# A change to a kernel

A Trainium2 kernel in Tile. Each change is traced through the code before it is run; then its result is given, and at the end why.

## The inputs

The reference program's inputs, by name, type and shape:

~~~text
x: float32 [8, 64, 128, 128]
L0_conv_w: float32 [64, 64, 3, 3]
L0_conv_b: float32 [64]
L1_conv_coef: float32 [64, 8]
L1_conv_scale_base: float32 [64]
L1_conv_scale_sp: float32 [64]
L1_conv_bias: float32 [64]
L2_conv_dw_w: float32 [256, 1, 3, 3]
L2_conv_dw_b: float32 [256]
L2_conv_pw_w: float32 [256, 256, 1, 1]
L2_conv_pw_b: float32 [256]
L2_conv_cv_w: float32 [256, 256, 3, 3]
L2_conv_cv_b: float32 [256]
L3_conv_embed_weight: float32 [512, 64]
~~~

## The kernel

This version passes the check below. Parts that the changes do not touch are left out, as marked.

~~~python
from collections import defaultdict, deque
from contextlib import ExitStack
from itertools import chain, count
import numpy as np
import concourse.bacc as bacc
import concourse.bass as bass
import concourse.tile as tile
from concourse import mybir
from concourse.bass_utils import run_bass_kernel_spmd
from concourse.masks import make_identity
F32 = mybir.dt.float32
U32 = mybir.dt.uint32
AF = mybir.ActivationFunctionType
ALU = mybir.AluOpType
ET = mybir.EngineType
AX = mybir.AxisListType
PSUM = bass.MemoryType.PSUM
P = 128
C = 64
H = W = 128
R = 16
NCH = H // R
RA = 32
HW2 = H // 2
NE = 512
# ... lines 26 to 28 left out
NB = 8
FAR = 3.0e38
NG = 4
M = 16
OG = C // M
NCH_0 = H // RA
NP = NCH_0 * OG
PADDED = (RA + 2) * (W + 2)
# ... lines 37 to 86 left out
class Net:
# ... lines 88 to 93 left out
        self.out_dram = out.rearrange("(n two) c h w -> n (two c) (h w)", two=2)
# ... lines 95 to 105 left out
    def setup(self, w0, b0, coef, sbase, ssp, bias1, dw_w, dw_b, pw_w, pw_b, cv_w, cv_b, embed):
# ... lines 107 to 110 left out
        self.pair = pair = ct([P, P], "pair")
        nc.gpsimd.memset(pair, 0.5)
        for base, mult, step in ((0, 1, -2), (1, -1, 2)):
# ... lines 114 to 127 left out
        self.per_image = ct([P, 2], "per_image")
# ... lines 129 to 153 left out
        with tc.tile_pool(name="setup", bufs=1) as sp, tc.tile_pool(name="setup_ps", bufs=2, space=PSUM) as pp:
# ... lines 155 to 158 left out
            with nc.allow_non_contiguous_dma("weights, once"):
                for i in range(2):
                    rows = slice(i * C, (i + 1) * C)
# ... lines 162 to 193 left out
            with nc.allow_non_contiguous_dma("weights, once"):
                for i in range(2):
                    rows = slice(i * C, (i + 1) * C)
# ... lines 197 to 218 left out
            for k in range(2):
                for p in range(5):
                    for h in range(2):
                        rows = slice(h * C, (h + 1) * C)
# ... lines 223 to 227 left out
            for i in range(2):
                rows = slice(i * C, (i + 1) * C)
# ... lines 230 to 234 left out
            for ab in range(2):
                for pos in range(4):
                    for kk in range(2):
                        half = 0.5 * HAAR[2 * ab + kk][pos]
                        rows = slice(kk * C, (kk + 1) * C)
# ... lines 240 to 247 left out
            with nc.allow_non_contiguous_dma("weights, once"):
                for i in range(2):
                    rows = slice(i * C, (i + 1) * C)
                    nc.sync.dma_start(out=self.dww[rows], in_=dw_w.rearrange("(c k) one kh kw -> c k (one kh kw)", k=4))
                    nc.sync.dma_start(out=self.dwb[rows], in_=dw_b.rearrange("(c k) -> c k", k=4))
                for ab in range(2):
                    for kk in range(2):
                        k = 2 * ab + kk
                        rows = slice(kk * C, (kk + 1) * C)
                        nc.sync.dma_start(out=pwn[rows, ab, :], in_=pwv[k])
                        nc.sync.dma_start(out=cvn[rows, ab, :, :], in_=cvv[k])
                        for n, b in enumerate((pw_b, cv_b)):
                            bv = b.rearrange("(c k one) -> k c one", k=4, one=1)
                            nc.sync.dma_start(out=b2[rows, n, ab : ab + 1], in_=bv[k])
# ... lines 262 to 272 left out
            for k in range(4):
# ... lines 274 to 277 left out
                for n in range(5):
                    taps = slice(2 * n, min(2 * n + 2, 9))
# ... lines 280 to 288 left out
            for k in range(4):
# ... lines 290 to 294 left out
                nc.vector.tensor_tensor(u[:, :, 2], u[:, :, 1], g[1], ALU.subtract)
                nc.vector.tensor_tensor(u[:, :, 1], u[:, :, 1], g[1], ALU.add)
                nc.vector.tensor_scalar(u[:, :, 1:3], u[:, :, 1:3], 0.5, None, ALU.mult)
# ... lines 298 to 327 left out
            nc.vector.tensor_tensor(esq, emb[0:C, 0], emb[0:C, 0], ALU.mult)
# ... lines 329 to 333 left out
            self.best = ct([P, NB, 8], "best")
            nc.gpsimd.memset(self.best, -FAR)
    def edge(self):
        nc = self.nc
        G = R // 2
# ... lines 339 to 343 left out
        for t in range(9):
            nc.vector.tensor_scalar(one[:, t : t + 1], iota, float(t), -1.0, ALU.is_equal, ALU.mult)
        self.edge_c = ct([P, G, 2], "edge_c")
        self.edge_r = [ct([P, HW2], f"edge_r{n}") for n in range(2)]
        for n in range(2):
# ... lines 349 to 355 left out
            nc.vector.tensor_tensor(self.edge_r[n][:, 0:1], sums[:, 1:2], one[:, row[0] : row[0] + 1], ALU.subtract)
            nc.vector.tensor_tensor(self.edge_r[n][:, HW2 - 1 : HW2], sums[:, 1:2], one[:, row[2] : row[2] + 1], ALU.subtract)
        self.edge_cm = ct([P, G], "edge_cm")
        nc.vector.tensor_scalar(self.edge_cm, self.edge_c[:, :, 1], -1.0, None, ALU.mult)
        self.edge_rm = [ct([P, HW2 // 2], f"edge_rm{n}") for n in range(2)]
        for n in range(2):
            nc.vector.tensor_scalar(self.edge_rm[n], self.edge_r[n][:, 1:HW2:2], -1.0, None, ALU.mult)
    def load(self, j):
        t = self.xpool.tile([P, R, W], F32, name=f"x_{j}", tag="x")
        self.nc.sync.dma_start(out=t.rearrange("p r w -> p (r w)"), in_=self.x0_last[:, j * R * W : (j + 1) * R * W])
        return t
    def raw_norm(self, pair, mr):
        stats = self.stats_tile("later")
        with self.tc.tile_pool(name="raw", bufs=2) as pool:
            for j in range(NCH):
                t = pool.tile([P, R * W], F32, name="raw")
                self.nc.sync.dma_start(out=t, in_=self.x_dram[pair][:, j * R * W : (j + 1) * R * W])
# ... lines 373 to 375 left out
        with self.tc.tile_pool(name="raw_ps", bufs=1, space=PSUM) as pp:
            yield from self.group_norm_steps(stats, mr, pp)
    def mr_tile(self):
        return self.small.tile([P, 2], F32, name="mr", tag="mr", bufs=8)
    def stats_tile(self, of, bufs=1):
        return self.small.tile([P, NCH * 4, 6], F32, name=f"stats_{of}", tag=f"stats_{of}", bufs=bufs)
# ... lines 382 to 390 left out
    def group_norm(self, stats, by_tile=False):
        with self.tc.tile_pool(name="gn_ps", bufs=1, space=PSUM) as pp:
            mr = self.mr_tile()
            for _ in self.group_norm_steps(stats, mr, pp, by_tile):
                pass
        return mr
    def group_norm_steps(self, stats, mr, pp, by_tile=False, tag="gn"):
# ... lines 398 to 406 left out
        if by_tile:
            own = sm.tile([P, OG, NG, 2], F32, name="own", tag="own", bufs=1)
            nc.vector.memset(own, 0.0)
            for o in range(OG):
                n = NCH * 4 // OG
                mo = sm.tile([P, 2], F32, name="mo", tag="mo")
                nc.vector.bn_aggr(mo, stats[:, n * o : n * (o + 1), :].rearrange("p n s -> p (n s)"))
                for g in range(NG):
                    rows = slice(2 * M * g, 2 * M * (g + 1))
                    nc.vector.tensor_copy(own[rows, o, g], mo[rows])
# ... lines 417 to 429 left out
        pm = product(self.pair, total)
        yield
        nc.vector.tensor_scalar(mr[:, 0:1], pm[:, 0:1], 1.0 / parts, None, ALU.mult)
        nc.vector.tensor_scalar(dv, mv[:, :, 0], mr[:, 0:1], None, ALU.subtract)
        nc.vector.tensor_tensor(dv, dv, dv, ALU.mult)
# ... lines 435 to 438 left out
        pv = product(self.pair, total)
        yield
        ve = sm.tile([P, 1], F32, name="ve", tag="ve")
        nc.vector.tensor_scalar(ve, pv[:, 0:1], 1.0 / parts, GN_EPS, ALU.mult, ALU.add)
        nc.gpsimd.tensor_tensor(mr[:, 1:2], ve, self.mhalf, ALU.pow)
        yield
    def normalize(self, out, in_, mr, rows=slice(0, P)):
        self.nc.vector.tensor_scalar(out, in_, mr[rows, 0:1], mr[rows, 1:2], ALU.subtract, ALU.mult)
    def load_chunk(self, pair, j, buf):
# ... lines 448 to 455 left out
        lo, hi, at = self.chunk_rows(xp, j)
        nc.sync.dma_start(out=at, in_=self.x_dram[pair][:, lo * W : hi * W].rearrange("p (r w) -> p r w", w=W))
        return xp
    def chunk_rows(self, xp, j):
        lo, hi = max(j * RA - 1, 0), min((j + 1) * RA + 1, H)
        return lo, hi, xp[:, lo - j * RA + 1 : hi - j * RA + 1, 1 : W + 1]
    def pad_first(self, mr):
        at = self.chunk_rows(self.x0.rearrange("p (r w) -> p r w", w=W + 2), 0)[2]
        self.normalize(at, at, mr)
    def layer0(self, pairs, mrs, stats, policy, totals, counts, steps):
        nc, tc = self.nc, self.tc
        NL = 2 * NG * NT
        bufs, merge_free, after, behind_1, behind_2, early = policy
# ... lines 469 to 471 left out
        with ExitStack() as ctx:
            bp = ctx.enter_context(tc.tile_pool(name="l0_bufs", bufs=1))
            sp = ctx.enter_context(tc.tile_pool(name="l0", bufs=1))
            pp = ctx.enter_context(tc.tile_pool(name="l0_ps", bufs=1, space=PSUM))
            ctx.enter_context(tc.manual_schedule(engines={ET.PE, ET.Activation, ET.DVE, ET.Pool}))
            number = count()
            free = [(0.0, next(number), bp.tile([P, RA * W], F32, name=f"buf{n}")) for n in range(bufs)]
            free.append((0.0, next(number), bp.tile([P, PADDED], F32, name="wide")))
            waiting, held, xps, pss, sums, sxs, sts, ys, lins, xr = [], {}, {}, {}, {}, {}, {}, {}, {}, []
            def banks(p):
                return pp.tile([P, 2, NE], F32, name=f"ps{p % 2}", tag=f"ps{p % 2}")
            def is_wide(buf):
                return buf.shape[1] == PADDED
            def release(at, buf):
                if waiting and is_wide(buf):
                    j = waiting.pop()
# ... lines 488 to 490 left out
                else:
                    free.append((at, next(number), buf))
            def load(j):
                waiting.append(j)
# ... lines 495 to 499 left out
            def pad(j):
                at = self.chunk_rows(xps[j], j % NCH_0)[2]
                self.normalize(at, at, mrs[pairs[0] + j // NCH_0])
# ... lines 503 to 510 left out
            def sum_channels(j, h):
                ps = sums[j, h] = banks(OG * j + 1)[:, h % 2, 0 : 3 * (W + 2)]
                for q, r, n in sum_rows(h):
                    nc.tensor.matmul(ps[2 * M * q : 2 * M * (q + 1), 0 : n * (W + 2)], self.negsum, xps[j][:, r : r + n, :], start=True, stop=True)
            def take_sums(j, h):
                t = sp.tile([P, 3 * (W + 2)], F32, name="sx")
                for q, r, n in sum_rows(h):
                    if n == 3 and q == 0:
                        last = [q for q, r, n in sum_rows(h) if n == 3][-1]
                        nc.scalar.copy(t[0 : 2 * M * (last + 1)], sums[j, h][0 : 2 * M * (last + 1)])
                    elif n < 3:
                        at = slice(2 * M * q, 2 * M * (q + 1))
# ... lines 523 to 525 left out
            def shift(j, t):
# ... lines 527 to 536 left out
            def linear(p):
                for q in range(2):
                    nc.tensor.matmul(pss[p][:, q, :], lins[p], sts[p // OG][:, q].rearrange("p r w -> p (r w)"), start=False, stop=False)
            def relu(p):
                ys[p] = sp.tile([P, 2, NE], F32, name="y")
                n = TOTALS.index(n_abs[p])
                nc.scalar.activation(ys[p], pss[p], AF.Relu, bias=self.b0[:, n, p % OG : p % OG + 1], scale=-1.0)
            def by_tile(dram, p):
                j, o = divmod(p % NP, OG)
                for g in range(NG):
                    for i in range(2):
                        d = dram[i * C + M * o : i * C + M * (o + 1), j * RA * W : (j + 1) * RA * W]
                        yield slice(2 * M * g + M * i, 2 * M * g + M * (i + 1)), d.rearrange("m (q g n) -> m q g n", q=2, g=NG)[:, :, g, :]
            def residual(p, n):
# ... lines 551 to 554 left out
                if n == 0:
                    xr.append(free.pop()[2][:, 0 : 2 * NE].rearrange("p (q n) -> p q n", q=2))
                nc.sync.dma_start(out=xr[0][at], in_=d)
            def finish(p):
                pair = pairs[p // NP]
# ... lines 560 to 562 left out
                if pair not in stats:
                    stats[pair] = self.stats_tile("first", 2)
                self.tile_stats(stats[pair], NCH * 4 // OG * o + 2 * j, ys[p].rearrange("p q n -> p (q n)"))
                for at, d in by_tile(self.x0_of[pair % 2], p):
# ... lines 567 to 570 left out
            def at(taps, f, *a):
                chores.append((taps, len(chores), f, a))
            for p in range(n_passes):
                begin, j = TAPS * p, p // OG
                if p % OG == 0:
# ... lines 576 to 581 left out
                    for t in range(FIRST_MAX, 9):
                        at(begin + 52 + 2 * t, shift, j, t)
# ... lines 584 to 606 left out
            done, at_pass = 0, {"ACT": 0, "DVE": 0}
# ... lines 608 to 611 left out
            def open_pass(p, engine):
                other = "DVE" if engine == "ACT" else "ACT"
# ... lines 614 to 618 left out
                left[p] = {"ACT": deque(), "DVE": deque()}
                for m in range(M):
                    k = n // M + (m < n % M)
                    left[p]["ACT"].append(deque((m, t) for t in range(k)))
                    left[p]["DVE"].append(deque((m, t) for t in range(k, 9)))
            def work(engine):
                p = at_pass[engine]
                while True:
# ... lines 627 to 637 left out
                    if p % OG == 0 and j - 1 in held and min(at_pass.values()) >= OG * j:
                        release(max(clock["ACT"], clock["DVE"]) + LATENCY, held.pop(j - 1))
# ... lines 640 to 643 left out
            def maxima(p, ts, narrow=False):
# ... lines 645 to 647 left out
                clock["DVE"] = max(clock["DVE"], since) + MAX
# ... lines 649 to 652 left out
            while done < TAPS * n_passes or chores:
# ... lines 654 to 662 left out
                if ready:
                    first = min(ready, key=lambda tile: tile[0])
                    starts["PE"] = max(clock["PE"], first[0])
                for engine in ("DVE", "ACT"):
# ... lines 667 to 670 left out
                if engine == "PE":
                    made.remove(first)
                    _, p, m, kind, span, buf, ab, other = first
                    clock["PE"] = starts["PE"] + SUM
                    if done % TAPS == 0:
                        pss[p] = banks(p)
                    sel = self.sel if kind == "A" else self.sel2
                    for q in range(2):
                        for g in range(NG):
                            rhs = ab[:, RA // 2 * q + 4 * g : RA // 2 * q + 4 * g + 4, :]
                            to = pss[p][2 * M * g : 2 * M * (g + 1), q, :]
                            nc.tensor.matmul(to, sel[:, M - 1 - m : 3 * M - 1 - m], rhs, start=(done % TAPS == 0), stop=((done + span) % TAPS == 0))
                    done += span
                    for b in (buf, other):
                        if b is not None:
                            release(clock["PE"] + LATENCY, b)
                    continue
                p, ts = work(engine)
                if engine == "ACT":
# ... lines 690 to 693 left out
                    nc.scalar.activation(ab, tap(p // OG, t), AF.Abs, bias=w[:, t : t + 1], scale=-1.0)
                    clock["ACT"] = max(clock["ACT"], since) + ABS
                    made.append((clock["ACT"] + LATENCY, p, m, "A", 1, buf, ab, None))
                    continue
                start = max(starts["DVE"], 0.0)
                behind = clock["PE"] - start + SUM * sum(1 for tile in made if tile[0] < start + FUSED)
                to_come = TAPS * (p + 1) - done
                if len(ts) >= 2 and len(free) >= merge_free and merges <= start + 2 * MAX and to_come > 24:
# ... lines 702 to 705 left out
                    merges = max(merges, clock["DVE"]) + MERGE
                    force = behind > after
                    made.append((merges + (SETTLED if force else UNSETTLED), p, m, "M", 2, buf, ab, other))
# ... lines 709 to 714 left out
                while ts and span <= fuse:
                    _, t = ts.popleft()
                    nc.vector.scalar_tensor_tensor(ab, tap(p // OG, t), w[:, t : t + 1], ab, ALU.max, ALU.add)
                    clock["DVE"] += FUSED
                    span += 1
                    force = False
                made.append((clock["DVE"] + LATENCY, p, m, "D", span, buf, ab, None))
    def layer1(self, mr, stats):
        nc, tc = self.nc, self.tc
        N = R * W // 2
        images = [slice(i * C, (i + 1) * C) for i in range(2)]
        with ExitStack() as ctx:
            sp = ctx.enter_context(tc.tile_pool(name="l1", bufs=2))
            xdp = ctx.enter_context(tc.tile_pool(name="l1_xd", bufs=3))
            cp = ctx.enter_context(tc.tile_pool(name="l1_c", bufs=1))
            pp = ctx.enter_context(tc.tile_pool(name="l1_ps", bufs=2, space=PSUM))
            def unit(n):
                return self.x[n // 2][:, n % 2 * R // 2 : (n % 2 + 1) * R // 2, :].rearrange("p r w -> p (r w)")
            def twice(n):
# ... lines 734 to 737 left out
                if n % 2 == 0:
                    self.x.append(self.load(n // 2))
# ... lines 740 to 747 left out
            nc.vector.tensor_copy(sb[:, 0:1], mr[:, 1:2])
            nc.vector.tensor_scalar(sb[:, 1:2], mr[:, 0:1], mr[:, 1:2], -1.0, ALU.mult, ALU.mult)
            zb = cp.tile([P, 2, 2], F32, name="zb")
            for i in range(2):
                pm = pp.tile([P, 2, 512], F32, name="pm", tag="pa")
                nc.tensor.matmul(pm[:, 0, 0:2], of_image[:, i, :], sb, start=True, stop=True)
                nc.vector.tensor_scalar(zb[:, i, :], pm[:, 0, 0:2], 2.5, None, ALU.mult)
            def end(n, pa, pb):
                xv = unit(n)
                u = sp.tile([P, N], F32, name="u", bufs=1)
                nc.vector.scalar_tensor_tensor(u, xv, mr[:, 0:1], pb.rearrange("p q n -> p (q n)"), ALU.is_ge, ALU.mult)
# ... lines 759 to 764 left out
            for n in range(2 * NCH):
# ... lines 766 to 771 left out
                for i in range(2):
                    z = work(f"z{i}")
                    nc.scalar.activation(z, xds[n][:, i, :], AF.Abs, bias=zb[:, i, 1:2], scale=zb[:, i, 0:1])
                    zs.append(z)
                for p in range(NQ // 2):
                    cubes, ws = [], []
                    for i in range(2):
# ... lines 779 to 781 left out
                        if on_act:
                            nc.scalar.activation(r, zs[i], AF.Relu, bias=kn, scale=-1.0)
                        else:
                            nc.vector.tensor_scalar(r, zs[i], kn, kn, ALU.min, ALU.subtract)
                        nc.scalar.activation(r3, r, AF.Square)
                        nc.vector.tensor_tensor(r3, r3, r, ALU.mult)
                        cubes.append(r3)
                        ws.append(p + 3 if on_act else p)
                    if p == 0:
                        sl = work("sl")
                        nc.scalar.activation(sl, xv, AF.Silu, bias=sb[:, 1:2], scale=sb[:, 0:1])
                    for q in range(2):
                        cols = slice(q * 512, (q + 1) * 512)
                        for k, to in enumerate((pa, pb)):
                            for i in range(2):
                                stop = k == 1 and p == NQ // 2 - 1
                                nc.tensor.matmul(to[images[i], q, :], dspl[:, k, ws[i], :], cubes[i][:, cols], start=(p == 0), stop=stop)
                        if p == 1:
                            nc.tensor.matmul(pa[:, q, :], dbase, sl[:, cols], start=False, stop=False)
# ... lines 801 to 803 left out
                if n + 3 < 2 * NCH:
                    xds.append(twice(n + 3))
            end(*late)
    def layer2(self, mr, stats):
        nc, tc = self.nc, self.tc
        S = HW2
        G = R // 2
        taps = [(di, dj, dj * 3 + di) for di in range(3) for dj in range(3)]
        images = [slice(i * C, (i + 1) * C) for i in range(2)]
        with ExitStack() as ctx:
            sp = ctx.enter_context(tc.tile_pool(name="l2", bufs=1))
            pp = ctx.enter_context(tc.tile_pool(name="l2_ps", bufs=3, space=PSUM))
            pi = ctx.enter_context(tc.tile_pool(name="l2_pi", bufs=2, space=PSUM))
            dws = sp.tile([P, 4, 9], F32, name="dws")
            nc.vector.tensor_scalar(dws, self.dww, mr[:, 1:2], 0.5, ALU.mult, ALU.mult)
            m4 = sp.tile([P, 1], F32, name="m4")
            nc.vector.tensor_scalar(m4, mr[:, 0:1], -4.0, None, ALU.mult)
# ... lines 821 to 826 left out
            inner = slice(1, S + 1)
            def transform(j):
# ... lines 829 to 831 left out
                for n, lo, hi in ((j, 4 if j else 0, R), (j + 1, 0, 4)):
                    if n == NCH:
                        nc.vector.memset(sub[:, :, row, inner], 0.0)
                        continue
                    xv = self.x[n][:, lo:hi]
                    s, d = (sp.tile([P, R, S], F32, name=name)[:, 0 : hi - lo] for name in ("hs", "hd"))
                    nc.vector.tensor_tensor(s, xv[:, :, 0:W:2], xv[:, :, 1:W:2], ALU.add)
                    nc.vector.tensor_tensor(d, xv[:, :, 0:W:2], xv[:, :, 1:W:2], ALU.subtract)
                    out = [sub[:, k, row : row + (hi - lo) // 2, inner] for k in range(4)]
                    nc.vector.scalar_tensor_tensor(out[0], s[:, 0 : hi - lo : 2], m4, s[:, 1 : hi - lo : 2], ALU.add, ALU.add)
                    nc.vector.tensor_tensor(out[1], s[:, 0 : hi - lo : 2], s[:, 1 : hi - lo : 2], ALU.subtract)
                    nc.vector.tensor_tensor(out[2], d[:, 0 : hi - lo : 2], d[:, 1 : hi - lo : 2], ALU.add)
                    nc.vector.tensor_tensor(out[3], d[:, 0 : hi - lo : 2], d[:, 1 : hi - lo : 2], ALU.subtract)
                    row += (hi - lo) // 2
            def depthwise(j):
# ... lines 847 to 849 left out
                if j == NCH - 1:
                    nc.gpsimd.memset(t[:, :, G + 1, inner], 0.0)
                at, n_rows = (1, G + 1) if j == 0 else (2, G - 1 if j == NCH - 1 else G)
                for k in range(4):
                    out = t[:, k, at : at + n_rows, inner]
                    for n, (di, dj, w) in enumerate(taps):
                        v = sub[:, k, at - 1 + di : at - 1 + di + n_rows, dj : dj + S]
                        wt = dws[:, k, w : w + 1]
                        if n == 0:
                            nc.scalar.activation(out, v, AF.Identity, bias=self.dwb[:, k : k + 1], scale=wt)
                        else:
                            nc.vector.scalar_tensor_tensor(out, v, wt, out, ALU.mult, ALU.add)
                d = [t[:, :, :, n : n + S - 1 : 2] for n in range(4)]
                v = sp.tile([P, 4, 4, G + 2, S // 2], F32, name="v", bufs=2)
                nc.vector.tensor_tensor(v[:, :, 0], d[0], d[2], ALU.subtract)
                nc.vector.tensor_tensor(v[:, :, 1], d[1], d[2], ALU.add)
                nc.vector.tensor_tensor(v[:, :, 2], d[2], d[1], ALU.subtract)
                nc.vector.tensor_tensor(v[:, :, 3], d[1], d[3], ALU.subtract)
                return v
            def convolve(j, v, oab):
                ms = []
                sides = {0: (slice(0, G), 0, self.edge_c[:, :, 0]), 3: (slice(0, G), S // 2 - 1, self.edge_cm)}
                for m in range(4):
                    if m % 2 == 0:
                        pair = pp.tile([P, 2, 2, G, S // 2], F32, name="m")
                    ps = pair[:, :, m % 2]
                    u2 = sp.tile([P, 4, 3, P], F32, name="u2", tag="u2", bufs=4)
                    nc.sync.dma_start(out=u2, in_=self.u2_dram[:, oab, m])
                    for k in range(4):
                        for di in range(3):
                            for i, rows in enumerate(images):
                                nc.tensor.matmul(ps[:, i], u2[rows, k, di, :], v[rows, k, m, di : di + G, :], start=(k == 0 and di == 0), stop=(k == 3 and di == 2))
                            if k == 0 and di == 0 and m in sides:
                                ends = [sides[m]]
                                for n, at in ((0, 0), (NCH - 1, G - 1)):
                                    if j == n:
                                        e = self.edge_rm[at > 0] if m else self.edge_r[at > 0][:, 0:S:2]
                                        ends.append((at, slice(0, S // 2), e))
                                for r, c, e in ends:
                                    for i, rows in enumerate(images):
                                        nc.tensor.matmul(ps[:, i, r, c], self.gam[rows, oab, :], e[rows], start=False, stop=False)
                    ms.append(ps)
                g = sp.tile([P, 2, G, S], F32, name="g", tag="g", bufs=4)
                m1, a, b = (sp.tile([P, 2, G, S // 2], F32, name=n) for n in ("m1", "ma", "mb"))
                nc.scalar.copy(m1, ms[1])
                nc.vector.tensor_tensor(a, ms[2], m1, ALU.add)
                nc.vector.tensor_tensor(b, m1, ms[2], ALU.subtract)
                nc.vector.tensor_tensor(g[:, :, :, 0:S:2], ms[0], a, ALU.add)
                nc.vector.tensor_tensor(g[:, :, :, 1:S:2], b, ms[3], ALU.subtract)
                g1 = g.rearrange("p i r c -> p (i r c)")
                nc.scalar.activation(g1, g1, AF.Gelu, bias=self.b2c[:, oab : oab + 1])
                return g
            def inverse(j, gs):
                xv = self.x[j].rearrange("p (r a) (w b) -> p r a w b", a=2, b=2)
                for pos in range(4):
                    py = pi.tile([P, G, S], F32, name="py")
                    for ab in range(2):
                        for i, rows in enumerate(images):
                            nc.tensor.matmul(py[rows], self.idwt[:, ab, pos, :], gs[ab][:, i], start=(ab == 0), stop=(ab == 1))
                    v = xv[:, :, pos // 2, :, pos % 2]
                    nc.vector.tensor_tensor(v, v, py, ALU.add)
                self.chunk_stats(stats, j)
            transform(0)
            dw = depthwise(0)
            late = None
            for j in range(NCH):
                done = dw
                if j + 1 < NCH:
                    transform(j + 1)
                    dw = depthwise(j + 1)
                gs = [convolve(j, done, 0)]
                if late is not None:
                    inverse(*late)
# ... lines 923 to 964 stand in the diff
                        in_=self.embed,
                        in_offset=bass.IndirectOffsetOnAxis(ap=ix[:, 0:1], axis=0),
                    )
            def add(j, r):
                q = pq.tile([P, 4, W], F32, name="q", tag="q")
                for n in range(4):
# ... lines 971 to 987 stand in the diff
        for n in range(steps):
            for f, *a in events.pop(n, ()):
                self.spend(".".join(f.__qualname__.split(".")[1::2]))
                f(*a)
            yield
        assert not events, sorted(events)
    def layer1_beside(self, pair, stats_in, stats, steps):
        nc, tc = self.nc, self.tc
        N, EACH = R * W // 2, 10
        images = [slice(i * C, (i + 1) * C) for i in range(2)]
        x_in = self.x0_of[pair % 2]
        events = defaultdict(list)
        def at(step, f, *a):
            events[step].append((f, *a))
        with ExitStack() as ctx:
            sp = ctx.enter_context(tc.tile_pool(name="b1", bufs=1))
            pp = ctx.enter_context(tc.tile_pool(name="b1_ps", bufs=1, space=PSUM))
            l1w = sp.tile([P, L1W], F32, name="l1w")
            nc.sync.dma_start(out=l1w, in_=self.l1w_dram)
            dspl = l1w[:, 0 : 10 * C].rearrange("p (k n c) -> p k n c", k=2, n=5)
            dbase, of_image = l1w[:, 10 * C : 12 * C], l1w[:, 12 * C :].rearrange("p (i n) -> p i n", i=2)
            mr = self.mr_tile()
            norm = self.group_norm_steps(stats_in, mr, pp, by_tile=True, tag="pa")
            sb = sp.tile([P, 2], F32, name="sb")
            zb = sp.tile([P, 2, 2], F32, name="zb")
            zs, xs, rs, cubes, sls, pas, pbs, us = {}, {}, {}, {}, {}, {}, {}, {}
            def scales():
                nc.vector.tensor_copy(sb[:, 0:1], mr[:, 1:2])
                nc.vector.tensor_scalar(sb[:, 1:2], mr[:, 0:1], mr[:, 1:2], -1.0, ALU.mult, ALU.mult)
            def of_both(i):
                pm = pas["pm", i] = pp.tile([P, 2], F32, name="pm", tag="pb" if i else "pa")
                nc.tensor.matmul(pm, of_image[:, i, :], sb, start=True, stop=True)
            def take_both(i):
                nc.vector.tensor_scalar(zb[:, i, :], pas.pop(("pm", i)), 2.5, None, ALU.mult)
            def load(n, i):
                t = zs[n, i] = sp.tile([P, N], F32, name="z", bufs=3)
                for h in range(2):
                    nc.sync.dma_start(out=t[images[h]], in_=x_in[images[i], n * N : (n + 1) * N])
            def load_x(n):
                xs[n] = sp.tile([P, N], F32, name="x1", bufs=2)
                nc.sync.dma_start(out=xs[n], in_=x_in[:, n * N : (n + 1) * N])
            def magnitude(n, i):
                nc.scalar.activation(zs[n, i], zs[n, i], AF.Abs, bias=zb[:, i, 1:2], scale=zb[:, i, 0:1])
            def ramp_on_act(n, p, i):
                rs[n, p, i] = sp.tile([P, N], F32, name="r", bufs=2)
                nc.scalar.activation(rs[n, p, i], zs[n, i], AF.Relu, bias=self.knots[:, p : p + 1], scale=-1.0)
            def ramp(n, p, i):
                kn = self.knots[:, p : p + 1]
                rs[n, p, i] = sp.tile([P, N], F32, name="r", bufs=2)
                nc.vector.tensor_scalar(rs[n, p, i], zs[n, i], kn, kn, ALU.min, ALU.subtract)
            def square(n, p, i):
                cubes[n, p, i] = sp.tile([P, N], F32, name="r3", bufs=3)
                nc.scalar.activation(cubes[n, p, i], rs[n, p, i], AF.Square)
            def cube(n, p, i):
                t = cubes[n, p, i]
                nc.vector.tensor_tensor(t, t, rs.pop((n, p, i)), ALU.mult)
            def silu(n):
                sls[n] = sp.tile([P, N], F32, name="sl", tag="sl")
                nc.scalar.activation(sls[n], xs[n], AF.Silu, bias=sb[:, 1:2], scale=sb[:, 0:1])
            def products(n, p):
# ... lines 1048 to 1050 left out
                ts = [cubes.pop((n, p, i)) for i in range(2)]
                for q in range(2):
                    cols = slice(q * 512, (q + 1) * 512)
                    for k, to in enumerate((pas[n], pbs[n])):
                        for i in range(2):
                            nc.tensor.matmul(to[images[i], q, :], dspl[:, k, ws[i], :], ts[i][:, cols], start=(p == 0), stop=(p == NQ // 2 - 1))
            def base(n):
                sl = sls.pop(n)
                for q in range(2):
                    nc.tensor.matmul(pas[n][:, q, :], dbase, sl[:, q * 512 : (q + 1) * 512], start=False, stop=False)
            def right(n):
                us[n] = sp.tile([P, N], F32, name="u", tag="sl")
                nc.vector.scalar_tensor_tensor(us[n], xs[n], mr[:, 0:1], pbs.pop(n).rearrange("p q n -> p (q n)"), ALU.is_ge, ALU.mult)
            def total(n):
                u, t = us.pop(n), xs.pop(n)
                nc.vector.scalar_tensor_tensor(u, pas.pop(n).rearrange("p q n -> p (q n)"), self.bias1, u, ALU.add, ALU.add)
# ... lines 1067 to 1075 left out
            for n in range(2 * NCH):
# ... lines 1077 to 1093 left out
    def layer2_beside(self, stats_in, stats, steps):
        nc, tc = self.nc, self.tc
        S, G = HW2, R // 2
        LEAD, EACH = 28, 50
        taps = [(di, dj, dj * 3 + di) for di in range(3) for dj in range(3)]
        images = [slice(i * C, (i + 1) * C) for i in range(2)]
        events = defaultdict(list)
        def at(step, f, *a):
            events[step].append((f, *a))
        with ExitStack() as ctx:
            sp = ctx.enter_context(tc.tile_pool(name="b2", bufs=1))
            pp = ctx.enter_context(tc.tile_pool(name="b2_ps", bufs=1, space=PSUM))
            pi = ctx.enter_context(tc.tile_pool(name="b2_pi", bufs=2, space=PSUM))
            mr = self.mr_tile()
            norm = self.group_norm_steps(stats_in, mr, pi, tag="py")
            dws = sp.tile([P, 4, 9], F32, name="dws")
            m4 = sp.tile([P, 1], F32, name="m4")
            def scales():
                nc.vector.tensor_scalar(dws, self.dww, mr[:, 1:2], 0.5, ALU.mult, ALU.mult)
                nc.vector.tensor_scalar(m4, mr[:, 0:1], -4.0, None, ALU.mult)
# ... lines 1114 to 1119 left out
            inner = slice(1, S + 1)
            xins, pss, gs, pys, w2s, xas = {}, {}, {}, {}, {}, {}
            def load(j, h, lo, hi):
                t = xins[j, h] = sp.tile([P, G // 2, W], F32, name="xin")
                nc.sync.dma_start(out=t[:, 0 : hi - lo], in_=self.x_of[1][:, lo * W : hi * W].rearrange("p (r w) -> p r w", w=W))
            def halo(j):
                nc.vector.tensor_copy(sub[:, :, 1:3, inner], sub[:, :, G + 1 : G + 3, inner])
                if j == NCH - 1:
                    nc.vector.memset(sub[:, :, G + 1, inner], 0.0)
            def columns(j, h, n):
# ... lines 1130 to 1133 left out
                nc.vector.tensor_tensor(d[:, 0:n], d[:, 0:n], t[:, 0:n, 1:W:2], ALU.subtract)
            def rows(j, h, n, row):
                s, d = xins.pop((j, h))
                out = [sub[:, k, row : row + n // 2, inner] for k in range(4)]
                nc.vector.scalar_tensor_tensor(out[0], s[:, 0:n:2], m4, s[:, 1:n:2], ALU.add, ALU.add)
                nc.vector.tensor_tensor(out[1], s[:, 0:n:2], s[:, 1:n:2], ALU.subtract)
                nc.vector.tensor_tensor(out[2], d[:, 0:n:2], d[:, 1:n:2], ALU.add)
                nc.vector.tensor_tensor(out[3], d[:, 0:n:2], d[:, 1:n:2], ALU.subtract)
            def depthwise(j, n):
                k, (di, dj, w) = n // 9, taps[n % 9]
                at, n_rows = (1, G + 1) if j == 0 else (2, G - 1 if j == NCH - 1 else G)
# ... lines 1145 to 1147 left out
                if n % 9 == 0:
                    nc.vector.tensor_scalar(out, v, wt, self.dwb[:, k : k + 1], ALU.mult, ALU.add)
                else:
                    nc.vector.scalar_tensor_tensor(out, v, wt, out, ALU.mult, ALU.add)
            def border(j):
                if j > 0:
                    nc.vector.tensor_copy(dws_of[j % 2][:, :, 0:2, inner], dws_of[(j - 1) % 2][:, :, G : G + 2, inner])
                if j == NCH - 1:
# ... lines 1156 to 1159 left out
            def products(j, oab, n):
                k, part = n // 3, n % 3
                weights = w2s.pop((j, oab, n))
                first = k == 0 and part == 0
                if first:
                    pss[j, oab] = pp.tile([P, 2, G, S], F32, name="cv")
                ps = pss[j, oab]
                for n in range(3 * part, 3 * part + 3):
                    di, dj, w = taps[n]
                    for i, r in enumerate(images):
                        v = dws_of[j % 2][r, k, di : di + G, dj : dj + S]
                        nc.tensor.matmul(ps[:, i], weights[r, w // 3, :], v, start=(k == 0 and n == 0), stop=(k == 3 and n == 8))
                if first:
                    ends = [(slice(0, G), slice(0, S, S - 1), self.edge_c)]
                    if j == 0:
                        ends.append((0, slice(0, S), self.edge_r[0]))
                    if j == NCH - 1:
                        ends.append((G - 1, slice(0, S), self.edge_r[1]))
                    for r, c, e in ends:
                        for i, rs in enumerate(images):
                            nc.tensor.matmul(ps[:, i, r, c], self.gam[rs, oab, :], e[rs], start=False, stop=False)
            def gelu(j, oab):
                g = gs[j, oab] = sp.tile([P, 2, G, S], F32, name=f"g{oab}")
                nc.scalar.activation(g.rearrange("p i r c -> p (i r c)"), pss.pop((j, oab)).rearrange("p i r c -> p (i r c)"), AF.Gelu, bias=self.b2c[:, oab : oab + 1])
            def rows_of(dram, j, a):
                return dram[:, j * R * W : (j + 1) * R * W].rearrange("p (r a w) -> p r a w", a=2, w=W)[:, :, a]
# ... lines 1186 to 1188 left out
            def inverse(j, pos):
                py = pys[j, pos] = pi.tile([P, G, S], F32, name="py", tag="py")
                for ab in range(2):
                    for i, r in enumerate(images):
                        nc.tensor.matmul(py[r], self.idwt[:, ab, pos, :], gs[j, ab][:, i], start=(ab == 0), stop=(ab == 1))
            def add(j, pos):
                v = xas[j, pos // 2][:, :, pos % 2 : W : 2]
                nc.vector.tensor_tensor(v, v, pys.pop((j, pos)), ALU.add)
            def store(j, a):
                t = xas.pop((j, a))
# ... lines 1199 to 1203 left out
            for j in range(NCH + 1):
                b, each = (7, LEAD) if j == 0 else (7 + LEAD + EACH * (j - 1), EACH)
                if j < NCH:
                    lo, row = (2 * G * j + 4, 3) if j else (0, 1)
                    hi = min(2 * G * (j + 1) + 4, H)
                    for h, s in enumerate((-4, -1, 1, 4) if j else range(5)):
                        to = min(lo + G // 2, hi)
                        if lo == to:
                            continue
                        at(max(b + s - 3, 0), load, j, h, lo, to)
                        at(b + s + 1, columns, j, h, to - lo)
                        if h == 0 and j > 0:
                            at(b + s + 2, halo, j)
                        at(b + s + 2, rows, j, h, to - lo, row)
                        row += (to - lo) // 2
                        lo = to
# ... lines 1220 to 1239 left out
    def layer3_beside(self, stats, pair, steps):
        nc, tc = self.nc, self.tc
        EACH, G = 23, R // 2
        events = defaultdict(list)
        def at(step, f, *a):
            events[step].append((f, *a))
        with ExitStack() as ctx:
            sp = ctx.enter_context(tc.tile_pool(name="b3", bufs=2))
            pd = ctx.enter_context(tc.tile_pool(name="b3_pd", bufs=3, space=PSUM))
            pq = ctx.enter_context(tc.tile_pool(name="b3_pq", bufs=1, space=PSUM))
            mr = self.mr_tile()
            norm = self.group_norm_steps(stats, mr, pq)
            xs, xns, sqs, pxs, xsqs, rows, qs = {}, {}, {}, {}, {}, {}, {}
# ... lines 1253 to 1257 left out
            def normalize(j):
                xns[j] = sp.tile([P, G, W], F32, name="xn")
                self.normalize(xns[j], xs[j], mr)
            def square(j):
                sqs[j] = sp.tile([P, G, W], F32, name="sq", bufs=1)
                nc.scalar.activation(sqs[j], xns[j], AF.Square)
            def sum_squares(j):
                px = pxs[j] = pq.tile([P, 2 * G], F32, name="px", tag="gn")
                for r in range(G):
                    nc.tensor.matmul(px[:, 2 * r : 2 * r + 2], sqs[j][:, r, :], self.per_image, start=True, stop=True)
            def take_squares(j):
                xsqs[j] = sp.tile([P, 2 * G], F32, name="xsq")
                nc.vector.tensor_scalar(xsqs[j], pxs.pop(j), 0.5, None, ALU.mult)
            def products(j, r):
                for img in range(2):
                    at = slice(img * C, (img + 1) * C)
                    n = 2 * r + img
                    ps = pd.tile([P, NE], F32, name="pd")
                    nc.tensor.matmul(ps, xns[j][at, r, :], emb[at, 0], start=True, stop=True)
                    t = sp.tile([P, NE], F32, name="t")
                    nc.scalar.activation(t, emb[:, 1], AF.Identity, bias=xsqs[j][:, n : n + 1])
                    rows[j, n] = ps, t
            def nearest(j, r):
                g = rows[j, r, "g"] = sp.tile([P, 2, C], F32, name="g", bufs=7)
                for img in range(2):
                    n = 2 * r + img
                    ps, t = rows.pop((j, n))
                    nd = sp.tile([P, NE], F32, name="nd")
                    mx = self.best[:, n % NB, :]
                    nc.vector.tensor_tensor_reduce(nd, ps, t, 1.0, -FAR, ALU.subtract, ALU.max, mx[:, 0:1])
                    ix = sp.tile([P, 8], U32, name="ix", bufs=4)
                    nc.vector.max_index(ix, mx, nd)
                    nc.gpsimd.indirect_dma_start(
                        out=g[:, img, :],
                        out_offset=None,
                        in_=self.embed,
                        in_offset=bass.IndirectOffsetOnAxis(ap=ix[:, 0:1], axis=0),
                    )
            def transpose(j, h):
                qs[j, h] = pq.tile([P, 4, W], F32, name="q", tag="gn")
                for n in range(4):
                    g = rows.pop((j, 4 * h + n, "g"))
                    nc.tensor.transpose(qs[j, h][:, n, :], g.rearrange("p i c -> p (i c)"), self.ident)
            def add(j, h):
                v = xs[j][:, 4 * h : 4 * h + 4, :]
                nc.vector.tensor_tensor(v, v, qs.pop((j, h)), ALU.add)
            def store(j):
                cols = slice(j * G * W, (j + 1) * G * W)
                nc.sync.dma_start(out=self.out_dram[pair][:, cols], in_=xs.pop(j).rearrange("p r w -> p (r w)"))
            for n in range(7):
                at(n, next, norm)
            for j in range(2 * NCH):
                b = 17 + EACH * j
                at(b - 14, load, j)
                at(b - 10, normalize, j)
                at(b - 9, square, j)
                at(b - 4, sum_squares, j)
                at(b - 2, take_squares, j)
                for r in range(G):
                    at(b + EACH * r // G, products, j, r)
                    at(b + EACH * r // G + 1, nearest, j, r)
                for h in range(G // 4):
                    at(b + EACH * h // 2 + 16, transpose, j, h)
                    at(b + EACH * h // 2 + 17, add, j, h)
                at(b + EACH // 2 + 19, store, j)
            yield from self.spread_out(events, steps)
    def run(self):
        tc = self.tc
        last = self.n_pairs - 1
        mrs = {0: self.mr0}
        stats = {}
        def raw(pair):
            mrs[pair] = self.mr_tile()
            return self.raw_norm(pair, mrs[pair])
        def beside():
            for pair in range(last):
                later = self.stats_tile("later")
                yield from self.layer1_beside(pair, stats.pop(pair), later, STEPS[0])
                between = self.stats_tile("between")
                yield from self.layer2_beside(later, between, STEPS[1])
                if pair + 2 <= last:
                    yield from self.padded(raw(pair + 2), STEPS[2])
                yield from self.layer3_beside(between, pair, STEPS[3])
        self.layer0([0], mrs, stats, ALONE, ABS_ALONE, [0] * (NP - 2) + [STEPS[2], 1], self.padded(raw(1), STEPS[2]))
        counts = []
        for pair in range(1, last + 1):
            total = sum(STEPS) + (1 - STEPS[2] if pair == last else 0)
            lead = 0 if pair == 1 else 20
            counts += [(total + lead) * (k + 1) // NP - (total + lead) * k // NP - (lead if k == 0 else 0) for k in range(NP)]
        self.layer0(range(1, last + 1), mrs, stats, BESIDE, ABS_BESIDE, counts, beside())
        self.first.close()
        self.x0_last = self.x0_of[last % 2]
        with tc.tile_pool(name="x", bufs=NCH) as self.xpool:
            later = self.stats_tile("later")
# ... lines 1352 to 1358 stand in the diff
            yield
        assert next(steps, self) is self
_INS = [
    "x",
    "L0_conv_w",
    "L0_conv_b",
    "L1_conv_coef",
    "L1_conv_scale_base",
    "L1_conv_scale_sp",
    "L1_conv_bias",
    "L2_conv_dw_w",
    "L2_conv_dw_b",
    "L2_conv_pw_w",
    "L2_conv_pw_b",
    "L2_conv_cv_w",
    "L2_conv_cv_b",
    "L3_conv_embed_weight",
]
def kernel(**inputs):
    nc = bacc.Bacc("TRN2", target_bir_lowering=False, num_devices=1, dynamic_dma_scratch_size=4096)
    arrays, args = {}, []
    for name in _INS:
        a = np.ascontiguousarray(inputs[name])
        arrays[f"in_{name}"] = a
        args.append(nc.dram_tensor(f"in_{name}", a.shape, mybir.dt.from_np(a.dtype), kind="ExternalInput").ap())
    shape = arrays["in_x"].shape
    args.append(nc.dram_tensor("out_0", shape, F32, kind="ExternalOutput").ap())
    with tile.TileContext(nc) as tc, ExitStack() as ctx:
        Net(ctx, tc, *args).run()
    r = run_bass_kernel_spmd(nc, [arrays], core_ids=[0])
    return r.results[0]["out_0"]
~~~

## The check

Each version is built for the chip and then run in the instruction-level simulator with its race detector on. The run must end, and the outputs must be finite and agree with the reference within bounds. A version can fail by a data race, a semaphore race, a deadlock, NaN or inf, wrong values, a read of memory that it has not written, or a refusal by the build. The simulator fills memory that was never written with NaN and refuses most reads of bytes that still belong to an earlier tile. Tile gives a tile its slot at its first write; tiles of one tag take their slots in the order in which the code first writes them, while other ready work may be reordered; a deadlock over slots is found when the kernel is built.

## Change 1, to the kernel above

~~~diff
--- before.py
+++ after.py
@@ -923,42 +923,59 @@
                 gs.append(convolve(j, done, 1))
                 late = (j, gs)
             inverse(*late)
-    def layer3(self, mr, pair):
+    def layer3(self, stats_in, pair):
         nc, tc = self.nc, self.tc
-        LATE = 6
+        LATE = 12
+        engines = {ET.PE, ET.Activation, ET.DVE, ET.Pool}
         with ExitStack() as ctx:
             sp = ctx.enter_context(tc.tile_pool(name="l3", bufs=2))
             tp = ctx.enter_context(tc.tile_pool(name="l3_tok", bufs=4))
-            pd = ctx.enter_context(tc.tile_pool(name="l3_pd", bufs=4, space=PSUM))
-            pq = ctx.enter_context(tc.tile_pool(name="l3_pq", bufs=2, space=PSUM))
-            xns, pxs, xsqs, gs = {}, {}, {}, {}
+            ctx.enter_context(tc.manual_schedule(engines=engines))
             emb = sp.tile([P, 2, NE], F32, name="emb", bufs=1)
             nc.sync.dma_start(out=emb, in_=self.emb_dram)
-            def prepare(j):
-                xns[j] = sp.tile([P, R, W], F32, name="xn")
-                self.normalize(xns[j], self.x[j], mr)
-                sq = sp.tile([P, R, W], F32, name="sq")
-                nc.scalar.activation(sq, xns[j], AF.Square)
-                px = pxs[j] = pq.tile([P, 2 * R], F32, name="px", tag="px")
-                for r in range(R):
-                    nc.tensor.matmul(px[:, 2 * r : 2 * r + 2], sq[:, r, :], self.per_image, start=True, stop=True)
-            def take_squares(j):
-                xsqs[j] = sp.tile([P, 2 * R], F32, name="xsq")
-                nc.vector.tensor_scalar(xsqs[j], pxs.pop(j), 0.5, None, ALU.mult)
+            mr = self.group_norm(stats_in)
+            pd = ctx.enter_context(tc.tile_pool(name="l3_pd", bufs=5, space=PSUM))
+            px_pool = ctx.enter_context(tc.tile_pool(name="l3_px", bufs=1, space=PSUM))
+            pq = ctx.enter_context(tc.tile_pool(name="l3_pq", bufs=2, space=PSUM))
+            shift = sp.tile([P, 1], F32, name="shift", bufs=1)
+            nc.vector.tensor_scalar(shift, mr[:, 0:1], mr[:, 1:2], -1.0, ALU.mult, ALU.mult)
+            xns, sqs, pxs, xsqs, gs = {}, {}, {}, {}, {}
+            def prepare(j, a):
+                if a == 0:
+                    xns[j] = sp.tile([P, R, W], F32, name="xn")
+                    sqs[j] = sp.tile([P, R, W], F32, name="sq")
+                rows = slice(a, a + 4)
+                nc.scalar.activation(xns[j][:, rows], self.x[j][:, rows], AF.Identity, bias=shift, scale=mr[:, 1:2])
+                nc.scalar.activation(sqs[j][:, rows], xns[j][:, rows], AF.Square)
+            def squares(j, lo, hi):
+                if lo == 0:
+                    pxs[j] = px_pool.tile([P, 2 * R], F32, name="px")
+                for r in range(lo, hi):
+                    nc.tensor.matmul(pxs[j][:, 2 * r : 2 * r + 2], sqs[j][:, r, :], self.per_image, start=True, stop=True)
+            def take_squares(j, lo, hi):
+                if lo == 0:
+                    xsqs[j] = sp.tile([P, 2 * R], F32, name="xsq")
+                nc.vector.tensor_scalar(xsqs[j][:, 2 * lo : 2 * hi], pxs[j][:, 2 * lo : 2 * hi], 0.5, None, ALU.mult)
             def nearest(j, r):
                 g = gs[j, r] = tp.tile([P, 2, C], F32, name="g", bufs=LATE + 6)
+                nds, pss = [], []
                 for img in range(2):
                     rows = slice(img * C, (img + 1) * C)
-                    n = 2 * r + img
                     ps = pd.tile([P, NE], F32, name="ps")
                     nc.tensor.matmul(ps, xns[j][rows, r, :], emb[rows, 0], start=True, stop=True)
+                    pss.append(ps)
+                for img in range(2):
+                    n = 2 * r + img
                     t = tp.tile([P, NE], F32, name="t")
                     nc.scalar.activation(t, emb[:, 1], AF.Identity, bias=xsqs[j][:, n : n + 1])
                     nd = tp.tile([P, NE], F32, name="nd")
+                    nds.append(nd)
                     mx = self.best[:, n % NB, :]
-                    nc.vector.tensor_tensor_reduce(nd, ps, t, 1.0, -FAR, ALU.subtract, ALU.max, mx[:, 0:1])
+                    nc.vector.tensor_tensor_reduce(nd, pss[img], t, 1.0, -FAR, ALU.subtract, ALU.max, mx[:, 0:1])
+                for img in range(2):
+                    n = 2 * r + img
                     ix = tp.tile([P, 8], U32, name="ix", bufs=8)
-                    nc.vector.max_index(ix, mx, nd)
+                    nc.vector.max_index(ix, self.best[:, n % NB, :], nds[img])
                     nc.gpsimd.indirect_dma_start(
                         out=g[:, img, :],
                         out_offset=None,
@@ -971,17 +988,29 @@
                     nc.tensor.transpose(q[:, n, :], gs.pop((j, r + n)).rearrange("p i c -> p (i c)"), self.ident)
                 v = self.x[j][:, r : r + 4, :]
                 nc.vector.tensor_tensor(v, v, q, ALU.add)
-                if r + 4 == R:
-                    cols = slice(j * R * W, (j + 1) * R * W)
-                    nc.sync.dma_start(out=self.out_dram[pair][:, cols], in_=self.x[j].rearrange("p r w -> p (r w)"))
-            prepare(0)
-            take_squares(0)
+                cols = slice((j * R + r) * W, (j * R + r + 4) * W)
+                nc.sync.dma_start(out=self.out_dram[pair][:, cols], in_=v.rearrange("p r w -> p (r w)"))
+            prepare(0, 0)
+            squares(0, 0, 4)
+            take_squares(0, 0, 4)
+            prepare(0, 4)
             for n in range(NCH * R + LATE):
                 j, r = divmod(n, R)
-                if j + 1 < NCH and r in (6, 12):
-                    (prepare if r == 6 else take_squares)(j + 1)
+                if j == 0 and r in (1, 5, 9):
+                    squares(0, r + 3, r + 7)
+                    take_squares(0, r + 3, r + 7)
+                    if r < 9:
+                        prepare(0, r + 7)
                 if j < NCH:
                     nearest(j, r)
+                if j + 1 < NCH:
+                    if r % 3 == 0 and r < 12:
+                        prepare(j + 1, r // 3 * 4)
+                    if r % 3 != 1 and 2 <= r <= 12:
+                        a = (r - 2) // 3 * 4 + (r - 2) % 3 * 2
+                        squares(j + 1, a, a + 2)
+                    if r == 14:
+                        take_squares(j + 1, 0, R)
                 if n >= LATE + 3 and (n - LATE - 3) % 4 == 0:
                     add(*divmod(n - LATE - 3, R))
     def spread_out(self, events, steps):
@@ -1352,7 +1381,7 @@
             self.layer1(self.group_norm(stats.pop(last), by_tile=True), later)
             between = self.stats_tile("between")
             self.layer2(self.group_norm(later), between)
-            self.layer3(self.group_norm(between), last)
+            self.layer3(between, last)
     def padded(self, steps, n):
         for _ in range(n):
             next(steps, None)
~~~

### Trace

1. The diff, hunk by hunk.
- Hunk 1, head: `layer3` takes `stats_in`; `LATE` 6 to 12; `manual_schedule` on PE, ACT, DVE, Pool; `group_norm` (pool `gn_ps`) moves inside; `l3_pd` 4 to 5 bufs; new pool `l3_px`, 1 buf; new tile `shift`.
- Hunk 1, helpers: `prepare` writes `xn` and `sq` four rows at a time on ACT; `squares` and `take_squares` take row ranges of `px`, `xsq`; `nearest` becomes three loops; tag `g` 12 to 18 bufs.
- Hunk 2: the store goes out per four rows; new prologue; new schedule for chunk 0 and chunk j+1.
- Hunk 3: `run` passes `between` in place of `mr`.

2. PSUM banks. `ps` is [P, 512] fp32, one bank, 5 bufs: 5. `px` is [P, 32] fp32, 128 B padded to a bank: 1. `q` is [P, 4, 128] fp32, 2048 B, 2 bufs: 2. The total is 8 of 8, as before (4 + 2 + 2). Does `gn_ps` make a ninth? `mr = self.group_norm(stats_in)` stands above the three PSUM pools, and its `with` block has ended when it returns. No other PSUM pool appears in the printed lines of `run` at this point.

3. SBUF per partition. `x`: 8 × 8192 = 65536 B. `l3`: `emb` 4096, `xn` 16384, `sq` 16384, `xsq` 256, `shift` tiny. `l3_tok`: `g` 18 × 512 = 9216, `t` 8192, `nd` 8192, `ix` 256. About 128.5 KB before constants. Growth is 6 × 512 = 3072 B plus `shift`, well inside 224 KiB.

4. The new normalisation. `normalize` gave (x − mean) × rstd. `shift` = `mr[:, 0:1]` × `mr[:, 1:2]` × −1 = −mean × rstd. The Trainium skill, "ScalarE: Activation LUTs", gives an activation as func(scale × in + bias), with either as a per-partition pointer, applied as one fused multiply-add. So Identity yields x × rstd − mean × rstd, equal up to fp32 rounding. All operands are fp32 in SBUF, starting at partition 0. `mr` is fully written inside `group_norm` (column 0 by DVE, column 1 by the `ALU.pow` line) before `shift` reads it; `shift` is written before `prepare(0, 0)`. A last-bit difference can flip the index only at a near tie between two codes, a small residual risk.

5. Chunk 0 by hand. Prologue: `prepare` rows 0–3, `squares` and `take_squares` rows 0–3 (columns 0–7), `prepare` rows 4–7.
- r = 0: `nearest(0, 0)` reads `xn` row 0, `xsq` columns 0, 1.
- r = 1: squares rows 4–7, take columns 8–15, `prepare(0, 8)`.
- r = 5: squares rows 8–11, columns 16–23, `prepare(0, 12)`.
- r = 9: squares rows 12–15, columns 24–31; `if r < 9` stops a `prepare(0, 16)`.
Each `squares` reads `sq` rows prepared earlier (prologue, r = 1, r = 5). `nearest` first needs rows 4, 8, 12 at r = 4, 8, 12, later than r = 1, 5, 9. `lo == 0` holds only in the prologue, so chunk 0 has one `px` and one `xsq`.

6. Chunk j+1 by hand. `prepare(j + 1, a)` runs at r = 0, 3, 6, 9 with a = 0, 4, 8, 12. `squares` runs for r in 2..12 with r % 3 ≠ 1: r = 2 gives a = 0; r = 3, a = 2; r = 5, a = 4; r = 6, a = 6; r = 8, a = 8; r = 9, a = 10; r = 11, a = 12; r = 12, a = 14. All 16 rows are covered once, each after its `prepare` (rows 4–5 at r = 5 after r = 3; rows 12–13 at r = 11 after r = 9). `take_squares(j + 1, 0, R)` at r = 14 reads all 32 columns. For j = 7 the guard `j + 1 < NCH` skips the block. The data order holds.

7. Does the single `px` slot survive steps 5 and 6 together? The pool line is `tc.tile_pool(name="l3_px", bufs=1, space=PSUM)` and the tile line `px_pool.tile([P, 2 * R], F32, name="px")` gives no other `bufs`. For j ≥ 1, `pxs[j]` is last read at r = 14 of chunk j−1, and `pxs[j + 1]` is first written at r = 2 of chunk j: the lives do not overlap.

For j = 0 they do. `pxs[0]` takes the slot in the prologue. At n = 2, `squares(1, 0, 2)` has `lo == 0` and first writes `pxs[1]`. At n = 5 and n = 9, `squares(0, 8, 12)`, `squares(0, 12, 16)` and their `take_squares` still write and read `pxs[0]`. The slot is free only after `take_squares(0, 12, 16)` at n = 9.

8. Can anything get round this? A free scheduler could hold back the `pxs[1]` matmuls. The change adds `tc.manual_schedule(engines=engines)` with PE in the set; `layer0` uses the same call to have its own simulated clock fix the order of instructions, so PE takes the order written. The Trainium skill, "TensorE: Matmul & The Clock Gate", states that matmuls start and end in program order, only weight loads being pulled ahead. The cycle:
- matmul into `pxs[1][:, 0:2]` (n = 2) needs the slot;
- the slot needs DVE's `take_squares(0, 12, 16)` (n = 9);
- that reads columns 24–31, written by the matmuls of `squares(0, 12, 16)`;
- those stand behind the n = 2 matmul on PE.
No printed line breaks it. It depends on no timing, and a deadlock over slots is found at build.

9. Remaining tags. `xn`, `sq`, 2 bufs: chunk j+1 is first written at r = 0 of chunk j, taking the slot of chunk j−1, whose last readers (`nearest(j − 1, 15)`, squares two chunks back or n = 9) are already issued. `xsq`, 2 bufs: chunk j+1 at r = 14, when chunk j−1 is finished. `ps`: two live per `nearest`, of 5. `nd`: two live, of 4.

`g`: `add` fires at n = 15, 19, …, after `nearest` of the same n. At n = 15 rows 0–15 are live, 16 tiles of 18; at n = 19 rows 4–19, again 16. The last n is 139, which gives `add(7, 12)`, so all 32 groups are added and stored.

10. `nearest` and the store. Slots `n % NB` for the two images differ, so both maxima stand until their `max_index`. `add(j, r)` overwrites `self.x[j]` rows at n ≥ 16j + 15, after the last `prepare` of chunk j has read them. The store's `v` is four contiguous rows, 512 elements, matching `cols`; row 124 ends at 128 × 128.

11. Weighing. The slot cycle on `px` between n = 2 and n = 9 of chunk 0 comes first: it is met while building and is certain if PE keeps the written order. A flipped index at a near tie is only possible and would come later. The doubt is whether the manual schedule lets a blocked matmul be passed. The forecast is a deadlock found at build.

Verdict before the run: it deadlocks (chance of passing: 7 in 100).

### Result

The version deadlocked.

~~~text
DeadlockException: Deadlock detected!
Tile px_101648 (needed by I-101649, InstMatmult from kernel.py::954) is waiting for a slot of tag 'px' (without tag= or offset=, a tile's tag is its name) of pool 'l3_px' (bufs=1); all of that tag's slots are held by px_101559.
Tile t_101713 (needed by I-101714, InstActivation from kernel.py::970) is waiting for a slot of tag 't' (without tag= or offset=, a tile's tag is its name) of pool 'l3_tok' (bufs=4); all of that tag's slots are held by t_101656, t_101660, t_101683, t_101687.
If the tiles on a line above must be live at the same time, raise bufs= for their tag or give some of them another tag.
  line 1415, in kernel: with tile.TileContext(nc) as tc, ExitStack() as ctx:
~~~

## Trying a fix

Steps 7 and 8 found it: px_101648 is pxs[1] of `squares(1, 0, 2)`, and px_101559 is pxs[0]. The waiting t_101713 is a consequence. Both chunks' sums must live together; two halves of one bank allow that while `l3_pd` keeps five.

~~~diff
--- before.py
+++ after.py
@@ -941,4 +941,5 @@
             nc.vector.tensor_scalar(shift, mr[:, 0:1], mr[:, 1:2], -1.0, ALU.mult, ALU.mult)
             xns, sqs, pxs, xsqs, gs = {}, {}, {}, {}, {}
+            px_both = px_pool.tile([P, 2, 2 * R], F32, name="px")
             def prepare(j, a):
                 if a == 0:
@@ -950,5 +951,5 @@
             def squares(j, lo, hi):
                 if lo == 0:
-                    pxs[j] = px_pool.tile([P, 2 * R], F32, name="px")
+                    pxs[j] = px_both[:, j % 2]
                 for r in range(lo, hi):
                     nc.tensor.matmul(pxs[j][:, 2 * r : 2 * r + 2], sqs[j][:, r, :], self.per_image, start=True, stop=True)
~~~

One tile takes its slot once, so no matmul waits for a `px` slot. Chunk 2 rewrites chunk 0's half from n = 18, after its last read at n = 9. The tile needs 256 B, still one bank. Each `start=True` clears bits in both halves, but every sum is a single matmul and its data stay. Remaining risks are a later fault that the deadlock hid and a flipped index at a near tie; a pass is likely. Chance of passing: 85 in 100.

The patched version passed the check.

The run confirms that the build no longer deadlocks and that the outputs agree; the patched version was not run on a chip. The patch cures the fault for the check and keeps five `ps` slots. "two halves of one bank" is wrong: they are two 128 B parts of a 256 B tile. `bufs=4` on `l3_pd` with `bufs=2` on `l3_px` would also fit in the eight banks; that version was not run.

## Why change 1 failed

The deciding rule comes from the message and the code: tiles of one tag that are live together need as many slots. Before the change, `px` had two slots in `l3_pq`, `prepare(0)` and `take_squares(0)` stood wholly before the loop, and `layer3` had no manual schedule.

On a chip. The build stops while the instructions are being ordered, so no program exists and nothing reaches a chip.

The trace in hindsight. Steps 7 and 8 decided it, and they hold. Step 8 inferred the meaning of `manual_schedule` from its use in `layer0`, not from a printed definition; the deadlock settles the doubt of step 11, since the blocked matmul was not passed. Step 2 rested partly on the printed lines of `run`; the patched version has the same pools and was built. Step 9 omitted tag `t`, whose wait is only a consequence. The near-tie risk of step 4 stands in the patched version too and did not fail the check.

To carry over. When the first chunk's work is spread into the loop while the next chunk is prefetched under a manual schedule, list the first write and last read of each tile of a tag for chunks 0 and 1 separately, and compare the number live together with the tag's slots; the steady-state trips may not show the overlap.
